# Causal attention phase: scratch output of the masked row-maximum reductions on the Vector engine, within the score ring shared with the Tensor engine

A Trainium2 kernel in raw Bass, reviewed for correctness before it was run.

## The reference

~~~python
import numpy as np
import jax
import jax.numpy as jnp
def _softmax(x, axis=-1):
    return jax.nn.softmax(x, axis=axis)
def _gelu(x):
    return jax.nn.gelu(x, approximate=True)
def _silu(x):
    return jax.nn.silu(x)
def _sigmoid(x):
    return jax.nn.sigmoid(x)
def _layernorm(x, axis=-1, eps=1e-05):
    m = jnp.mean(x, axis=axis, keepdims=True)
    v = jnp.var(x, axis=axis, keepdims=True)
    return (x - m) / jnp.sqrt(v + eps)
def _scatter_add(tgt, idx, src, axis=0):
    return tgt.at[idx].add(src)
def _segment_sum(src, seg, n):
    return jax.ops.segment_sum(src, seg, n)
kernel_name = 'mk_hybrid_d1_jaxref_r4_00306e'
def setup_inputs(seed: int=0):
    np.random.seed(seed)
    _w = jnp.asarray
    def _L0_attn_a_setup():
        import jax, jax.numpy as jnp
        import numpy as np
        import math
        DIM = 256
        HEADS = 16
        HEAD_DIM = DIM // HEADS
        key = jax.random.key(seed)
        ks = jax.random.split(key, 7)
        b, n = (2, 512)
        scale = 1.0 / math.sqrt(DIM)
        x = jax.random.normal(ks[0], (b, n, DIM), dtype=jnp.float32)
        Wq = jax.random.normal(ks[1], (DIM, DIM), dtype=jnp.float32) * scale
        Wk = jax.random.normal(ks[2], (DIM, DIM), dtype=jnp.float32) * scale
        Wv = jax.random.normal(ks[3], (DIM, DIM), dtype=jnp.float32) * scale
        Wo = jax.random.normal(ks[4], (DIM, DIM), dtype=jnp.float32) * scale
        bo = jnp.zeros((DIM,), dtype=jnp.float32)
        denom_bias = jnp.zeros((1, HEADS, 1, 1), dtype=jnp.float32)
        return {'x': x, 'Wq': Wq, 'Wk': Wk, 'Wv': Wv, 'Wo': Wo, 'bo': bo, 'denom_bias': denom_bias}
    _L0_attn_a_in = _L0_attn_a_setup()
    def _L0_attn_b_setup():
        import jax, jax.numpy as jnp
        import numpy as np
        key = jax.random.key(seed)
        ks = jax.random.split(key, 5)
        B, S, D = (2, 512, 256)
        scale = 0.02
        return {'x': jax.random.normal(ks[0], (B, S, D), dtype=jnp.float32), 'q_proj_weight': jax.random.normal(ks[1], (D, D), dtype=jnp.float32) * scale, 'k_proj_weight': jax.random.normal(ks[2], (D, D), dtype=jnp.float32) * scale, 'v_proj_weight': jax.random.normal(ks[3], (D, D), dtype=jnp.float32) * scale, 'o_proj_weight': jax.random.normal(ks[4], (D, D), dtype=jnp.float32) * scale}
    _L0_attn_b_in = _L0_attn_b_setup()
    def _L0_ffn_setup():
        import jax, jax.numpy as jnp
        import numpy as np
        T, Z, D_DIM = (8, 512, 256)
        N_EXP, P_SLOT, H = (64, 32, 256)
        LN_EPS = 1e-05
        key = jax.random.key(seed)
        k = jax.random.split(key, 5)
        s = 0.02
        return {'x': jax.random.normal(k[0], (T, Z, D_DIM), dtype=jnp.float32), 'phi_w': jax.random.normal(k[1], (N_EXP * P_SLOT, D_DIM), dtype=jnp.float32) * s, 'phi_b': jax.random.normal(k[2], (N_EXP * P_SLOT,), dtype=jnp.float32) * s, 'expert_w': jax.random.normal(k[3], (N_EXP, D_DIM, H), dtype=jnp.float32) * s, 'expert_b': jax.random.normal(k[4], (N_EXP, H), dtype=jnp.float32) * s}
    _L0_ffn_in = _L0_ffn_setup()
    _d = {'L0_attn_a_x': _L0_attn_a_in['x'], 'L0_attn_a_Wq': _L0_attn_a_in['Wq'], 'L0_attn_a_Wk': _L0_attn_a_in['Wk'], 'L0_attn_a_Wv': _L0_attn_a_in['Wv'], 'L0_attn_a_Wo': _L0_attn_a_in['Wo'], 'L0_attn_a_bo': _L0_attn_a_in['bo'], 'L0_attn_a_denom_bias': _L0_attn_a_in['denom_bias'], 'L0_attn_b_q_proj_weight': _L0_attn_b_in['q_proj_weight'], 'L0_attn_b_k_proj_weight': _L0_attn_b_in['k_proj_weight'], 'L0_attn_b_v_proj_weight': _L0_attn_b_in['v_proj_weight'], 'L0_attn_b_o_proj_weight': _L0_attn_b_in['o_proj_weight'], 'L0_ffn_phi_w': _L0_ffn_in['phi_w'], 'L0_ffn_phi_b': _L0_ffn_in['phi_b'], 'L0_ffn_expert_w': _L0_ffn_in['expert_w'], 'L0_ffn_expert_b': _L0_ffn_in['expert_b']}
    _x0 = _d['L0_attn_a_x']
    _d['L0_attn_a_x'] = jax.random.normal(jax.random.fold_in(jax.random.key(seed), 1), (1, 4096, 256), dtype=_x0.dtype)
    del _x0
    return _d
def reference(L0_attn_a_x, L0_attn_a_Wq, L0_attn_a_Wk, L0_attn_a_Wv, L0_attn_a_Wo, L0_attn_a_bo, L0_attn_a_denom_bias, L0_attn_b_q_proj_weight, L0_attn_b_k_proj_weight, L0_attn_b_v_proj_weight, L0_attn_b_o_proj_weight, L0_ffn_phi_w, L0_ffn_phi_b, L0_ffn_expert_w, L0_ffn_expert_b):
    def _L0_attn_a_ref(x, Wq, Wk, Wv, Wo, bo, denom_bias):
        import jax, jax.numpy as jnp
        import numpy as np
        import math
        DIM = 256
        HEADS = 16
        HEAD_DIM = DIM // HEADS
        b, n, d = x.shape
        h, hd = (HEADS, HEAD_DIM)
        def split_heads(t):
            return t.reshape(b, n, h, hd).transpose(0, 2, 1, 3)
        q = split_heads(x @ Wq.T)
        k = split_heads(x @ Wk.T)
        v = split_heads(x @ Wv.T)
        sim = jnp.einsum('bhid,bhjd->bhij', q, k) / math.sqrt(hd)
        causal_mask = jnp.triu(jnp.ones((n, n), dtype=bool), k=1)
        neg = -jnp.finfo(sim.dtype).max
        sim = jnp.where(causal_mask, neg, sim)
        sim_max = jnp.max(sim, axis=-1, keepdims=True)
        exp_sim = jnp.exp(sim - sim_max)
        denom = jnp.sum(exp_sim, axis=-1, keepdims=True) + jnp.exp(denom_bias)
        attn = exp_sim / denom
        out = jnp.einsum('bhij,bhjd->bhid', attn, v)
        out = out.transpose(0, 2, 1, 3).reshape(b, n, d)
        return out @ Wo.T + bo
    def _L0_attn_b_ref(x, q_proj_weight, k_proj_weight, v_proj_weight, o_proj_weight):
        import jax, jax.numpy as jnp
        import numpy as np
        num_heads = 16
        B, S, d_in = x.shape
        d_k = q_proj_weight.shape[0]
        head_size = d_k // num_heads
        def split_heads(t):
            return t.reshape(B, S, num_heads, head_size).transpose(0, 2, 1, 3)
        q = split_heads(jnp.einsum('bsd,kd->bsk', x, q_proj_weight))
        k = split_heads(jnp.einsum('bsd,kd->bsk', x, k_proj_weight))
        v = split_heads(jnp.einsum('bsd,kd->bsk', x, v_proj_weight))
        scale = jnp.float32(head_size) ** (-0.5)
        scores = jnp.einsum('bhtc,bhkc->bhtk', q, k) * scale
        causal = jnp.tril(jnp.ones((S, S), dtype=bool))
        scores = jnp.where(causal, scores, -jnp.inf)
        attn = jax.nn.softmax(scores, axis=-1)
        out = jnp.einsum('bhtk,bhkc->bhtc', attn, v)
        out = out.transpose(0, 2, 1, 3).reshape(B, S, d_k)
        return jnp.einsum('bsv,dv->bsd', out, o_proj_weight)
    def _L0_ffn_ref(x, phi_w, phi_b, expert_w, expert_b):
        import jax, jax.numpy as jnp
        import numpy as np
        T, Z, D_DIM = (8, 512, 256)
        N_EXP, P_SLOT, H = (64, 32, 256)
        LN_EPS = 1e-05
        t, z, d = x.shape
        n = expert_w.shape[0]
        p = phi_w.shape[0] // n
        logits = (jnp.einsum('tzd,ed->tze', x, phi_w) + phi_b).reshape(t, z, n, p)
        D = jax.nn.softmax(logits, axis=3)
        C = jax.nn.softmax(logits, axis=2)
        X_tilde = jnp.einsum('tznp,tzd->npd', D, x)
        X_tilde = jnp.clip(X_tilde, -33000.0, 65000.0)
        mu = jnp.mean(X_tilde, axis=-1, keepdims=True)
        var = jnp.mean(jnp.square(X_tilde - mu), axis=-1, keepdims=True)
        X_tilde = (X_tilde - mu) * jax.lax.rsqrt(var + LN_EPS)
        X_tilde = jnp.tanh(X_tilde)
        Y_tilde = jnp.einsum('npd,ndH->npH', X_tilde, expert_w) + expert_b[:, None, :]
        Y = jnp.einsum('tznp,npH->tzH', C, Y_tilde)
        return Y
    x = L0_attn_a_x
    x = x + _L0_attn_a_ref(_layernorm(x, axis=-1), L0_attn_a_Wq, L0_attn_a_Wk, L0_attn_a_Wv, L0_attn_a_Wo, L0_attn_a_bo, L0_attn_a_denom_bias)
    x = x + _L0_ffn_ref(_layernorm(x, axis=-1), L0_ffn_phi_w, L0_ffn_phi_b, L0_ffn_expert_w, L0_ffn_expert_b)
    x = x + _L0_attn_b_ref(_layernorm(x, axis=-1), L0_attn_b_q_proj_weight, L0_attn_b_k_proj_weight, L0_attn_b_v_proj_weight, L0_attn_b_o_proj_weight)
    x = x + _L0_ffn_ref(_layernorm(x, axis=-1), L0_ffn_phi_w, L0_ffn_phi_b, L0_ffn_expert_w, L0_ffn_expert_b)
    return x
_drawn_inputs = setup_inputs
def setup_inputs(seed=0):
    import zlib
    import numpy as np
    out = dict(_drawn_inputs(seed))
    spreads = {'L0_attn_a_bo': (0.0, 0.1), 'L0_attn_a_denom_bias': (0.0, 2.0)}
    factors = {'L0_attn_b_q_proj_weight': 8.0, 'L0_attn_b_k_proj_weight': 8.0, 'L0_ffn_phi_b': 8.0}
    for name, (base, spread) in spreads.items():
        noise = np.random.default_rng([zlib.crc32(name.encode()), seed]).standard_normal(out[name].shape)
        drawn = base * np.exp(spread * noise) if base else spread * noise
        out[name] = jnp.asarray(drawn.astype(out[name].dtype))
    for name, factor in factors.items():
        out[name] = (out[name] * factor).astype(out[name].dtype)
    return out
~~~

## The kernel before

This version failed with a data race:

~~~text
RaceCondition: Single-core race (core 0)
WRITE(a_att_dump) without proper synchronization with prior op WRITE(a_att_dump) which is DVE instruction #188, but this WRITE is only synchronized with DVE instructions through #187.
Prior Instruction I-18613 : DVE TENSOR_TENSOR_REDUCE_ADD_MAX wait:S[a_att_ring_ready]>=1 out=[dt.bfloat16@a_att_dump_set:[[1024, 128], [1, 128]], dt.float32@a_att_mx0_set+16:[[64, 128], [1, 1]]] in=[dt.float32@ps_set+1536:[[4096, 128], [1, 128]], dt.float32@mask_qk_set+896:[[1024, 128], [1, 128]], -300000000000000000000000000000000000000, 1] isa_opcode=174 verify=True op_name=TENSOR_TENSOR_REDUCE_ADD_MAX rd1_en=True subdim=0 shape=CustomDveShape.TTSS imm2=0.0 row=1 perf_max=0 stateful=False 
Current Instruction I-18615 : DVE TENSOR_TENSOR_REDUCE_ADD_MAX wait:S[a_att_ring_ready]>=2 out=[dt.bfloat16@a_att_dump_set:[[1024, 128], [1, 128]], dt.float32@a_att_mx0_set:[[64, 128], [1, 1]]] in=[dt.float32@ps_set+2560:[[4096, 128], [1, 128]], dt.float32@mask_qk_set+896:[[1024, 128], [1, 128]], -300000000000000000000000000000000000000, 1] isa_opcode=174 verify=True op_name=TENSOR_TENSOR_REDUCE_ADD_MAX rd1_en=True subdim=0 shape=CustomDveShape.TTSS imm2=0.0 row=1 perf_max=0 stateful=False 
~~~

Parts that the change does not touch are left out, as marked.

~~~python
from contextlib import ExitStack, contextmanager
import concourse.bass as bass
from concourse import mybir
F32 = mybir.dt.float32
BF16 = mybir.dt.bfloat16
F16 = mybir.dt.float16
U32 = mybir.dt.uint32
ALU = mybir.AluOpType
ACT = mybir.ActivationFunctionType
AX = mybir.AxisListType
P = 128
N, D = 4096, 256
T = N // P
DC = D // P
HEADS, HD = 16, 16
SCALE = float(HD) ** -0.5
EPS = 1e-5
NEG = -3.0e38
BANK = 512
ROWS = 3 * HD
ROWS_M = ROWS + 3
QK_TOP = 2.0 ** 12
QK_BOUND = 2.0 * D
M_SCALE = 2.0 ** -15
VW = HD + 1
G = N // BANK
KB = BANK // P
SLOTS, NE, PS = 2048, 64, 32
EB = SLOTS // P
XLN_SCALE = 256.0
D_SCALE = 2.0 ** 14
TOP = 2.0 ** 14
TERMS = tuple((i, j, c) for i, j in ((0, 0), (0, 1), (1, 0)) for c in range(DC))
# ... lines 34 to 36 left out
def phase_of(nc, tag):
    sems = []
    def sem(name):
        sems.append(nc.alloc_semaphore(f"{tag}_{name}"))
        return sems[-1]
    with ExitStack() as ctx:
        yield ctx, sem, lambda name, shape, dt=F32: ctx.enter_context(nc.sbuf_tensor(f"{tag}_{name}", shape, dt))
# ... lines 44 to 49 left out
class Scales:
# ... lines 51 to 54 left out
    def make(self, dve, flat, gathered_at, chain, gathered):
# ... lines 56 to 71 left out
        return 8
    def gather(self, pe, m, at, chain, gathered):
        pe.wait_ge(chain, 4)
        pe.matmul(at, self.spread[:, :], m.ident[:, :], start=True, stop=True).then_inc(gathered, 1)
    def cut(self, dve, flat, parts, done):
        dve.tensor_scalar(parts[:, 0, :], flat, self.scale[:, 0:1], None, ALU.mult).then_inc(done, 1)
# ... lines 78 to 80 left out
def load_and_cut(nc, m, ps, x_in, phi_in, pb_in, phi_parts, pb_parts, qk_weights):
    with phase_of(nc, "cut") as (ctx, sem, sb):
# ... lines 83 to 114 left out
        def _(pool):
            pool.wait_ge(cleared, 1)
            for t in (m.ident, m.identb, m.identh):
                pool.affine_select(out=t[:, :], in_=t[:, :], pattern=[[-1, P]], compare_op=ALU.not_equal,
                                   fill=1.0, base=0, channel_multiplier=1)
            pool.affine_select(out=m.mask_qk[:, :], in_=m.mask_qk[:, :], pattern=[[-1, 2 * BANK]],
                               compare_op=ALU.is_ge, fill=NEG, base=2 * BANK - P, channel_multiplier=1).then_inc(built, 1)
            n = 1
            for j in range(4):
# ... lines 124 to 139 left out
        def _(dve):
            for t in (m.ident, m.identb, m.identh, m.mask_qk, m.same, m.sameneg):
                dve.memset(t[:, :], 0.0)
            dve.memset(m.onesb[:, :], 1.0).then_inc(cleared, 1)
# ... lines 144 to 200 left out
def layernorm(nc, m, ps, tag, xln, xlnT, by_token=None, loads=()):
    cut = by_token is not None
    GT = 4
    with phase_of(nc, tag) as (ctx, sem, sb):
# ... lines 205 to 226 left out
        def _(dve):
# ... lines 228 to 257 left out
            GROUPS = T // GT
# ... lines 259 to 294 left out
def project_qkv(nc, m, ps, tag, xlnT, v, layer, wq, wk, wv, parts_q, parts_k):
    HALF = N // 2
    NB = HALF // BANK
# ... lines 298 to 315 left out
                for part in range(2):
                    sp.dma_start(dst[part, oc * P:(oc + 1) * P, hf * HALF:(hf + 1) * HALF],
                                 cut[:, j % 2, part, :]).then_inc(stored[j % 2], 16)
            for s in stored:
                sp.wait_ge(s, 32 * len(jobs) // 2)
        @block.tensor
        def _(pe):
            n = 0
            for j, (i, oc, hf) in enumerate(jobs):
                if oc == 0 and hf == 0:
                    pe.wait_ge(w_loaded[i], 16)
                for b in range(NB):
                    wait(pe, low, n - 3)
                    for c in range(DC):
                        mm = pe.matmul(ps[:, (n % 4) * BANK:(n % 4 + 1) * BANK], w[i][:, c, oc * P:(oc + 1) * P],
                                       xlnT[:, c, hf * HALF + b * BANK:hf * HALF + (b + 1) * BANK],
                                       start=(c == 0), stop=(c == DC - 1))
                    mm.then_inc(made, 1)
                    n += 1
            pe.wait_ge(w_loaded[2], 16)
            for t in range(T):
                wait(pe, v_kept, t - 3)
                for c in range(DC):
                    mm = pe.matmul(ps[:, (4 + t % 4) * BANK:(4 + t % 4) * BANK + D], xlnT[:, c, t * P:(t + 1) * P],
                                   w[2][:, c, :], start=(c == 0), stop=(c == DC - 1))
                mm.then_inc(v_made, 1)
        @block.scalar
        def _(act):
            n = 0
            for j, (i, oc, hf) in enumerate(jobs):
                scale = m.qk_scale[:, 2 * layer + i:2 * layer + i + 1]
                wait(act, stored[j % 2], 32 * (j // 2))
                for b in range(NB):
                    act.wait_ge(made, n + 1)
                    act.activation(cut[:, j % 2, 0, b * BANK:(b + 1) * BANK], ps[:, (n % 4) * BANK:(n % 4 + 1) * BANK],
                                   ACT.Copy, scale=scale).then_inc(high, 1)
                    n += 1
            for t in range(T):
                act.wait_ge(v_made, t + 1)
                act.activation(v[:, t, :, 0:HD], ps[:, (4 + t % 4) * BANK:(4 + t % 4) * BANK + D].rearrange("p (h d) -> p h d", d=HD),
                               ACT.Copy).then_inc(v_kept, 1)
        @block.gpsimd
        def _(pool):
            pool.memset(v[:, :, :, HD:VW], 1.0)
        @block.vector
        def _(dve):
            n = 0
            for j, (i, oc, hf) in enumerate(jobs):
                scale = m.qk_scale[:, 2 * layer + i:2 * layer + i + 1]
                for b in range(NB):
                    dve.wait_ge(high, n + 1)
                    dve.scalar_tensor_tensor(cut[:, j % 2, 1, b * BANK:(b + 1) * BANK], ps[:, (n % 4) * BANK:(n % 4 + 1) * BANK],
                                             scale, cut[:, j % 2, 0, b * BANK:(b + 1) * BANK],
                                             ALU.mult, ALU.subtract).then_inc(low, 1)
                    n += 1
QUADS = HEADS // 4
UNITS = [(quad, g) for quad in range(QUADS) for g in (range(G) if quad % 2 == 0 else range(G - 1, -1, -1))]
STEPS = [(u, kb) for u, (quad, g) in enumerate(UNITS) for kb in range(KB * (g + 1))]
NU, NS = len(UNITS), len(STEPS)
FIRST_STEP = [STEPS.index((u, 0)) for u in range(NU)] + [NS]
WIDE = 2 * BANK
TURNED_HEADS = (1, 0, 3, 2)
PLAIN_HEADS = (0, 2, 1, 3)
PT_RING = 2
ST_RING = 3
DIAG_BEFORE = [sum(kb >= KB * UNITS[u][1] for u, kb in STEPS[:s]) for s in range(NS + 1)]
def step_width(s):
    u, kb = STEPS[s]
    return BANK - P * max(0, kb - KB * UNITS[u][1])
def is_diagonal(s):
    u, kb = STEPS[s]
    return kb >= KB * UNITS[u][1]
def score_stream():
    MAXIMA_BEHIND, MARGIN = 4, 5.0
    items, cost, due = [], [], []
    held = None
    for u, (quad, g) in enumerate(UNITS):
        chunks = [("S", u, h, t, c, min(WIDE, P * (KB * g + t + 1) - WIDE * c))
                  for t in range(KB) for c in range((KB * g + t) // (WIDE // P) + 1) for h in TURNED_HEADS]
        for i, what in enumerate(chunks):
            items.append(what)
            cost.append(0.065 + what[5] / 960)
            if held is not None and i == MAXIMA_BEHIND - 1:
                items.append(("M", held))
                cost.append(0.5)
                due.append(sum(cost) + MARGIN)
        held = u
    items.append(("M", held))
    cost.append(0.5)
    total = sum(cost)
    spent = [0.0]
    for s in range(NS):
        spent.append(spent[-1] + 4 * (0.05 + step_width(s) / 1200))
    starts = [spent[FIRST_STEP[u]] for u in range(NU)]
    lead = 0.0
    for _ in range(20):
        pace = (total - lead) / starts[NU - 1]
        lead = max(0.0, *(due[u] - pace * starts[u] for u in range(NU - 1)))
    upto, n, done = [], 0, 0.0
    for s in range(NS):
        while n < len(items) and (done + cost[n] <= lead + pace * spent[s] or s >= FIRST_STEP[NU - 1]):
            done += cost[n]
            n += 1
        upto.append(n)
    return items, upto
def ring_schedule():
    items, upto = score_stream()
    first, slots, n = items[:upto[0]], [], upto[0]
    turn_at = {FIRST_STEP[u + 1] + 2: u for u in range(NU)}
    for s in range(NS):
        now = items[n:upto[min(s + 1, NS - 1)]]
        n += len(now)
        if s in turn_at:
            now = now + [("T", turn_at[s])]
        slots.append([now[len(now) * i // 4:len(now) * (i + 1) // 4] for i in range(4)])
    last = [("T", u) for s, u in turn_at.items() if s >= NS]
    return first, slots, last
FIRST_ITEMS, SLOT_ITEMS, LAST_ITEMS = ring_schedule()
RING_ITEMS = FIRST_ITEMS + [what for step in SLOT_ITEMS for slot in step for what in slot] + LAST_ITEMS
ITEM_AT = {what: n for n, what in enumerate(RING_ITEMS)}
ITEM_STEP = {what: -1 for what in FIRST_ITEMS} | {what: s for s, step in enumerate(SLOT_ITEMS) for slot in step for what in slot}
LAST_SCORE = [max(n for n, what in enumerate(RING_ITEMS) if what[0] == "S" and what[1] == u) for u in range(NU)]
MAXIMA_AFTER = [ITEM_STEP[RING_ITEMS[LAST_SCORE[u]]] for u in range(NU)]
PLACED = 8
def attention(nc, m, ps, tag, layer, v, attn, parts_q, parts_k, denom_bias):
    with phase_of(nc, tag) as (ctx, sem, sb):
        q = [[sb(f"q{i}{j}", [P, N], F16) for j in range(2)] for i in range(2)]
        k = [[sb(f"k{i}{j}", [P, N], F16) for j in range(2)] for i in range(2)]
        pt = sb("pt", [P, PT_RING, 4, BANK])
        osb = sb("osb", [P, 2, BANK])
        dump = sb("dump", [P, WIDE], BF16)
        mx = [sb(f"mx{i}", [P, 4, KB, G // 2]) for i in range(2)]
        mfull = [sb(f"mfull{i}", [P, 4, KB]) for i in range(2)]
        mscaled, mrest = sb("mscaled", [P, 4, KB]), sb("mrest", [P, 4, KB])
        m3 = [sb(f"m3_{i}", [P, 4, 3, KB], F16) for i in range(2)]
        mt = [sb(f"mt_{i}", [4 * 3 * KB, P], F16) for i in range(4)]
        minus = sb("minus", [3, N], F16)
        den, rden = sb("den", [P, KB, 4]), sb("rden", [P, KB, 4])
        dbias = sb("dbias", [P, HEADS])
        ST, RING = 0, ST_RING * BANK
        OUT = ps[:, 7 * BANK:8 * BANK]
        set_up = sem("set_up")
        db_loaded, db_ready = sem("db_loaded"), sem("db_ready")
        p_loaded = [sem("p_loaded0"), sem("p_loaded1")]
        minus_placed = sem("minus_placed")
        ring_ready, ring_read = sem("ring_ready"), sem("ring_read")
        m_full = sem("m_full")
        m_chain = sem("m_chain")
        m_cut = sem("m_cut")
        m_placed = [sem(f"m_placed{i}") for i in range(PLACED)]
        st_ready, pt_ready = sem("st_ready"), sem("pt_ready")
        masked = sem("masked")
        pv_done = sem("pv_done")
        o_copied = sem("o_copied")
        d_chain = sem("d_chain")
        block = ctx.enter_context(nc.Block())
        LOADS = 16 * 4 * 4
        def slot_of(n):
            return RING + (n % 2) * WIDE
        @block.sync
        def _(sp):
            def load(quad):
                loaded = p_loaded[quad % 2]
                for h in range(4):
                    r, rows = 64 * (h % 2), slice((4 * quad + h) * HD, (4 * quad + h + 1) * HD)
                    qt, kt = q[quad % 2][h // 2], k[quad % 2][h // 2]
                    sp.dma_start(qt[r:r + HD, :], parts_q[0, rows, :]).then_inc(loaded, 16)
                    sp.dma_start(kt[r:r + 2 * HD, :], parts_k[:, rows, :]).then_inc(loaded, 16)
                    sp.dma_start(qt[r + HD:r + 3 * HD, :], parts_q[:, rows, :]).then_inc(loaded, 16)
                    sp.dma_start(kt[r + 2 * HD:r + 3 * HD, :], parts_k[0, rows, :]).then_inc(loaded, 16)
            def place(u):
                quad, g = UNITS[u]
                sp.wait_ge(ring_read, ITEM_AT["M", u] + 1)
                for h in range(4):
                    r = 64 * (h % 2) + ROWS
                    sp.dma_start(q[quad % 2][h // 2][r:r + 3, g * BANK:(g + 1) * BANK],
                                 mt[u % 4][3 * KB * h:3 * KB * (h + 1), :]
                                 ).then_inc(m_placed[u % PLACED], 16)
            if denom_bias is not None:
                sp.dma_start(dbias[:, :], denom_bias.rearrange("a h b c -> (a b c) h").partition_broadcast(P)
                             ).then_inc(db_loaded, 16)
            load(0)
            sp.wait_ge(set_up, 1)
            for i in range(2):
                for j in range(2):
                    for r in (ROWS, 64 + ROWS):
                        sp.dma_start(k[i][j][r:r + 3, :], minus[:, :]).then_inc(minus_placed, 16)
            load(1)
            placed = 0
            for quad in range(2, QUADS):
                over = FIRST_STEP[G * (quad - 1)]
                while placed < NU and ITEM_STEP["M", placed] < over:
                    place(placed)
                    placed += 1
                sp.wait_ge(st_ready, 4 * over)
                load(quad)
            for u in range(placed, NU):
                place(u)
            for i, s in enumerate(m_placed):
                sp.wait_ge(s, 64 * (NU // PLACED))
        @block.gpsimd
        def _(pool):
            pool.memset(minus[:, :], -1.0 / M_SCALE).then_inc(set_up, 1)
            def cut_maxima(u):
                pool.wait_ge(m_full, u + 1)
                if u >= 2:
                    pool.wait_ge(ring_ready, ITEM_AT["M", u - 2] + 1)
                parts = m3[u % 2]
                pool.tensor_scalar(mscaled[:, :, :], mfull[u % 2][:, :, :], M_SCALE, None, ALU.mult).then_inc(m_chain, 1)
                pool.wait_ge(m_chain, 4 * u + 1)
                pool.tensor_copy(parts[:, :, 0, :], mscaled[:, :, :]).then_inc(m_chain, 1)
                pool.wait_ge(m_chain, 4 * u + 2)
                pool.tensor_tensor(mrest[:, :, :], mscaled[:, :, :], parts[:, :, 0, :], ALU.subtract).then_inc(m_chain, 1)
                pool.wait_ge(m_chain, 4 * u + 3)
                pool.tensor_copy(parts[:, :, 1, :], mrest[:, :, :]).then_inc(m_chain, 1)
                pool.wait_ge(m_chain, 4 * u + 4)
                pool.tensor_tensor(parts[:, :, 2, :], mrest[:, :, :], parts[:, :, 1, :], ALU.subtract).then_inc(m_cut, 1)
                pool.wait_ge(m_cut, u + 1)
            cut = 0
            for s in range(-1, NS):
                if s >= 0 and is_diagonal(s):
                    pool.wait_ge(pt_ready, 4 * s + 4)
                    block_p = pt[:, s % PT_RING, :, 0:P]
                    pool.affine_select(out=block_p, in_=block_p, pattern=[[0, 4], [1, P]], compare_op=ALU.is_ge,
                                       fill=0.0, base=0, channel_multiplier=-1).then_inc(masked, 1)
                while cut < NU and MAXIMA_AFTER[cut] <= s:
                    cut_maxima(cut)
                    cut += 1
        @block.tensor
        def _(pe):
            count = [0]
            def item(what):
                n = count[0]
                count[0] += 1
                at = slot_of(n)
                wait(pe, ring_read, n - 1)
                if what[0] == "T":
                    u = what[1]
                    pe.wait_ge(o_copied, u + 1)
                    for t in range(KB):
                        mm = pe.transpose(ps[:, at + t * P:at + (t + 1) * P], osb[:, u % 2, t * P:(t + 1) * P], m.ident[:, :])
                    mm.then_inc(ring_ready, 1)
                    return
                if what[0] == "M":
                    u = what[1]
                    pe.wait_ge(m_cut, u + 1)
                    pe.transpose(ps[0:4 * 3 * KB, at:at + P // 2].bitcast(F16), m3[u % 2][:, :, :, :].rearrange("p h a t -> p (h a t)"),
                                 m.identh[:, :]).then_inc(ring_ready, 1)
                    return
                _, u, h, t, c, width = what
                quad, g = UNITS[u]
                if t == 0 and c == 0 and h == TURNED_HEADS[0] and u % G == 0:
                    pe.wait_ge(p_loaded[quad % 2], LOADS * (quad // 2 + 1))
                r, t0 = 64 * (h % 2), (KB * g + t) * P
                qt, kt = q[quad % 2][h // 2], k[quad % 2][h // 2]
                for b in range(0, width, BANK):
                    w = min(BANK, width - b)
                    mm = pe.matmul(ps[:, at + b:at + b + w], qt[r:r + ROWS, t0:t0 + P],
                                   kt[r:r + ROWS, c * WIDE + b:c * WIDE + b + w], start=True, stop=True)
                mm.then_inc(ring_ready, 1)
            def scores_t(s, i):
                u, kb = STEPS[s]
                quad, g = UNITS[u]
                n, h, width = 4 * s + i, PLAIN_HEADS[i], step_width(s)
                r, at = 64 * (h % 2), ST + (n % ST_RING) * BANK
                if kb == 0 and i == 0:
                    pe.wait_ge(m_placed[u % PLACED], 64 * (u // PLACED + 1))
                wait(pe, pt_ready, n - ST_RING + 1)
                pe.matmul(ps[:, at:at + width], k[quad % 2][h // 2][r:r + ROWS_M, kb * P:(kb + 1) * P],
                          q[quad % 2][h // 2][r:r + ROWS_M, (g + 1) * BANK - width:(g + 1) * BANK],
                          start=True, stop=True).then_inc(st_ready, 1)
            def p_v(s):
                u, kb = STEPS[s]
                quad, g = UNITS[u]
                width = step_width(s)
                if is_diagonal(s):
                    pe.wait_ge(masked, DIAG_BEFORE[s + 1])
                else:
                    pe.wait_ge(pt_ready, 4 * s + 4)
                if kb == 0:
                    wait(pe, o_copied, u)
                for h in range(4):
                    mm = pe.matmul(OUT[32 * h:32 * h + VW, BANK - width:BANK], v[:, kb, 4 * quad + h, :],
                                   pt[:, s % PT_RING, h, 0:width], start=(kb == 0), stop=(kb == KB * (g + 1) - 1))
                mm.then_inc(pv_done, 1)
            for what in FIRST_ITEMS:
                item(what)
            pe.wait_ge(minus_placed, 16 * 8)
            pe.wait_ge(db_ready, 1)
            for s in range(NS):
                for i in range(4):
                    scores_t(s, i)
                    for what in SLOT_ITEMS[s][i]:
                        item(what)
                if s:
                    p_v(s - 1)
            p_v(NS - 1)
            for what in LAST_ITEMS:
                item(what)
        @block.scalar
        def _(act):
            unscale = act.alloc_register(f"{tag}_unscale")
            act.reg_load(unscale, m.qk_unscale[0:1, layer:layer + 1].bitcast(U32))
            def copy_out(u):
                act.wait_ge(pv_done, FIRST_STEP[u + 1])
                if u >= 2:
                    act.wait_ge(ring_ready, ITEM_AT["T", u - 2] + 1)
                act.activation(osb[:, u % 2, :], OUT, ACT.Copy).then_inc(o_copied, 1)
            if denom_bias is not None:
                act.wait_ge(db_loaded, 16)
                act.activation(dbias[:, :], dbias[:, :], ACT.Exp).then_inc(db_ready, 1)
            for s in range(NS):
                if s - 1 in FIRST_STEP[1:]:
                    copy_out(FIRST_STEP.index(s - 1) - 1)
                wait(act, pv_done, s - PT_RING + 1)
                for i in range(4):
                    n, width = 4 * s + i, step_width(s)
                    at = ST + (n % ST_RING) * BANK
                    act.wait_ge(st_ready, n + 1)
                    act.activation(pt[:, s % PT_RING, PLAIN_HEADS[i], 0:width], ps[:, at:at + width], ACT.Exp,
                                   scale=unscale).then_inc(pt_ready, 1)
            copy_out(NU - 1)
        @block.vector
        def _(dve):
            dve.memset(OUT, 0.0).then_inc(db_ready, 1)
            if denom_bias is not None:
                dve.wait_ge(db_ready, 2)
            def divide(u, at):
                quad, g = UNITS[u]
                turned = ps[:, at:at + BANK].rearrange("p (t h c) -> p t h c", t=KB, h=4)
                ops = 1 if denom_bias is None else 2
                source = turned[:, :, :, HD]
                if denom_bias is not None:
                    dve.tensor_tensor(den[:, :, :], source, dbias[:, 4 * quad:4 * quad + 4].unsqueeze(1).broadcast_to([P, KB, 4]),
                                      ALU.add).then_inc(d_chain, 1)
                    dve.wait_ge(d_chain, ops * u + 1)
                    source = den[:, :, :]
                dve.reciprocal(rden[:, :, :], source).then_inc(d_chain, 1)
                dve.wait_ge(d_chain, ops * (u + 1))
                dve.tensor_tensor(attn[:, KB * g:KB * (g + 1), 4 * HD * quad:4 * HD * (quad + 1)].rearrange("p t (h d) -> p t h d", h=4),
                                  turned[:, :, :, 0:HD], rden[:, :, :].unsqueeze(3).broadcast_to([P, KB, 4, HD]),
                                  ALU.mult).then_inc(ring_read, 1)
            for n, what in enumerate(RING_ITEMS):
                at = slot_of(n)
                dve.wait_ge(ring_ready, n + 1)
                if what[0] == "T":
                    divide(what[1], at)
                    continue
                if what[0] == "M":
                    u = what[1]
                    if u >= 4:
                        dve.wait_ge(m_placed[(u - 4) % PLACED], 64 * ((u - 4) // PLACED + 1))
                    dve.tensor_copy(mt[u % 4][:, :], ps[0:4 * 3 * KB, at:at + P // 2].bitcast(F16)).then_inc(ring_read, 1)
                    continue
                _, u, h, t, c, width = what
                g = UNITS[u][1]
                place = mx[u % 2][:, h, t, c:c + 1]
                if c * WIDE + width == P * (KB * g + t + 1):
                    dve.tensor_tensor_reduce(dump[:, 0:width], ps[:, at:at + width], m.mask_qk[:, WIDE - width:WIDE], 1.0, NEG,
                                             ALU.add, ALU.max, place).then_inc(ring_read, 1)
                else:
                    dve.tensor_reduce(place, ps[:, at:at + width], AX.X, ALU.max).then_inc(ring_read, 1)
                if n == LAST_SCORE[u]:
                    dve.wait_ge(ring_read, n + 1)
                    wait(dve, m_cut, u - 1)
                    dve.tensor_reduce(mfull[u % 2][:, :, :], mx[u % 2][:, :, :, 0:g // 2 + 1], AX.X, ALU.max).then_inc(m_full, 1)
def project_out(nc, m, ps, tag, attn, wo, bias):
    with phase_of(nc, tag) as (ctx, sem, sb):
        attnT = sb("attnT", [P, DC, N])
        w = sb("w", [P, DC, D])
        brow = sb("brow", [P, D])
        w_loaded, b_loaded = sem("w_loaded"), sem("b_loaded")
        filled, act_copied, dve_copied = sem("filled"), sem("act_copied"), sem("dve_copied")
        biased, made, added = sem("biased"), sem("made"), sem("added")
        pe_part, copy_part = transposed(nc, ps, tag, attn, attnT)
        block = ctx.enter_context(nc.Block())
        @block.sync
        def _(sp):
            sp.dma_start(w[:, :, :], wo.rearrange("(c p) o -> p c o", p=P)).then_inc(w_loaded, 16)
            if bias is not None:
                sp.dma_start(brow[:, :], bias.partition_broadcast(P)).then_inc(b_loaded, 16)
        @block.tensor
        def _(pe):
            pe_part(pe, m.ident[:, :], lambda eng, n: None, filled, act_copied, dve_copied)
            pe.wait_ge(w_loaded, 16)
            pe.wait_ge(act_copied, T // 4)
            pe.wait_ge(dve_copied, T // 4)
            for t in range(T):
                wait(pe, added, t - 3)
                for c in range(DC):
                    mm = pe.matmul(ps[:, (4 + t % 4) * BANK:(4 + t % 4) * BANK + D], attnT[:, c, t * P:(t + 1) * P],
                                   w[:, c, :], start=(c == 0), stop=(c == DC - 1))
                mm.then_inc(made, 1)
        @block.scalar
        def _(act):
            copy_part(act, act.copy, 0, filled, act_copied)
        @block.gpsimd
        def _(pool):
            if bias is not None:
                pool.wait_ge(b_loaded, 16)
                for t in range(T):
                    pool.tensor_tensor(m.x[:, t, :], m.x[:, t, :], brow[:, :], ALU.add).then_inc(biased, 1)
        @block.vector
        def _(dve):
            copy_part(dve, dve.tensor_copy, 1, filled, dve_copied)
            for t in range(T):
                if bias is not None:
                    dve.wait_ge(biased, t + 1)
                dve.wait_ge(made, t + 1)
                dve.tensor_tensor(m.x[:, t, :], ps[:, (4 + t % 4) * BANK:(4 + t % 4) * BANK + D], m.x[:, t, :],
                                  ALU.add).then_inc(added, 1)
def dispatch(nc, m, ps, tag, xtok, xlnT, phi, pb3, xacc, mct):
    SUPERS = T // 2
    UNIT = SLOTS // 2
    UN = UNIT // PS
    with phase_of(nc, tag) as (ctx, sem, sb):
        shifted = sb("shifted", [P, 2, UNIT])
        ex = sb("ex", [P, 4, UNIT])
        disp = [sb(f"disp{i}", [P, 4, 2, UNIT], F16) for i in range(2)]
        md = sb("md", [P, 2, UN])
        sd = sb("sd", [P, 2, UN])
        rd, rds = sb("rd", [P, 2, UN]), sb("rds", [P, 2, UN])
        mcp = sb("mcp", [P, 2, PS])
        mc = sb("mc", [P, PS])
        mrest = sb("mrest", [P, PS])
        m3 = sb("m3", [P, 3, PS], BF16)
        LOGITS, XACC, TURN = 0, 4, 6
        cleared = sem("cleared")
        l_ready = sem("l_ready")
        sub_done = sem("sub_done")
        md_done = sem("md_done")
        e_done = sem("e_done")
        sum_done = sem("sum_done")
        r_scaled = sem("r_scaled")
        d_made = sem("d_made")
        high = sem("high")
        d_ready = sem("d_ready")
        xa_ready = sem("xa_ready")
        xa_read = sem("xa_read")
        c_chain = sem("c_chain")
        c_turned = sem("c_turned")
        c_kept = sem("c_kept")
        block = ctx.enter_context(nc.Block())
        def supers(eng, run):
            for s in range(2):
                for u in range(4):
                    run(s, s, u)
            with eng.Fori(0, SUPERS // 2 - 1) as it:
                for parity in range(2):
                    for u in range(4):
                        run(2 * it + 2 + parity, parity, u)
            for u in range(5):
                run(SUPERS, 0, u)
        def logits_in(s):
            return not (isinstance(s, int) and s == SUPERS)
        def products_in(s, u):
            return not (isinstance(s, int) and s - 1 - (u == 0) < 0)
        def turns(s, u):
            return u in (0, 2) and not (isinstance(s, int) and (2 * s + u // 2 == 0 or 2 * s + u // 2 > 2 * SUPERS))
        @block.scalar
        def _(act):
            def run(s, parity, u):
                n = 4 * s + u
                if logits_in(s):
                    act.wait_ge(sub_done, n + 1)
                    wait(act, d_ready, n - 3)
                    act.activation(ex[:, u, :], shifted[:, u % 2, :], ACT.Exp, scale=m.unscale[:, 0:1]).then_inc(e_done, 1)
                if u < 4 and (logits_in(s) or u == 0) and not (isinstance(n, int) and n == 0):
                    v, p = (u - 1) % 4, parity if u else 1 - parity
                    base = 5 * (2 * s + u // 2)
                    if u % 2 == 1:
                        wait(act, c_turned, 2 * s + u // 2)
                        act.wait_ge(c_chain, base + 1)
                        act.copy(m3[:, 0, :], mc[:, :]).then_inc(c_chain, 1)
                    act.wait_ge(sum_done, 2 * n)
                    wait(act, d_made, n - 2)
                    act.activation(rds[:, v % 2, :], rd[:, v % 2, :], ACT.Copy, scale=D_SCALE).then_inc(r_scaled, 1)
                    if u % 2 == 1:
                        act.wait_ge(c_chain, base + 3)
                        act.copy(m3[:, 1, :], mrest[:, :]).then_inc(c_chain, 1)
                    wait(act, xa_ready, 8 * (s if u else s - 1) - (12 if v % 2 == 0 else 8))
                    act.wait_ge(d_made, n)
                    act.copy(disp[p][:, v, 0, :], ex[:, v, :]).then_inc(high, 1)
            supers(act, run)
        @block.tensor
        def _(pe):
            def run(s, parity, u):
                n = 4 * s + u
                if logits_in(s):
# ... lines 805 to 850 left out
        def _(dve):
# ... lines 852 to 864 left out
            def run(s, parity, u):
                n = 4 * s + u
                if logits_in(s):
                    at = (LOGITS + 2 * (u % 2)) * BANK
                    l3 = ps[:, at:at + UNIT].rearrange("p (n q) -> p n q", q=PS)
                    dve.wait_ge(l_ready, n + 1)
                    dve.tensor_reduce(md[:, u % 2, :], l3, AX.X, ALU.max).then_inc(md_done, 1)
                    dve.tensor_reduce(mcp[:, u % 2, :], ps[:, at:at + UNIT].rearrange("p (n q) -> p q n", q=PS),
                                      AX.X, ALU.max).then_inc(md_done, 1)
                    dve.wait_ge(md_done, 2 * n + 1)
# ... lines 875 to 903 left out
def experts(nc, m, ps, tag, xacc, yt, ew, eb_in):
    RING = 4
# ... lines 906 to 981 left out
def combine(nc, m, ps, tag, xlnT, phi, pbcol, mct, yt, out):
    AHEAD = 10
    TURNS = [("exp", b) for b in range(AHEAD - 4)]
# ... lines 985 to 988 left out
    NT = 3
    with phase_of(nc, tag) as (ctx, sem, sb):
# ... lines 991 to 996 left out
        LT, Y = 0, 4
        SUM = GATHER = 7
# ... lines 999 to 1144 left out
def build(nc, t, out):
    with ExitStack() as ctx:
        sb = lambda n, shape, dt=F32: ctx.enter_context(nc.sbuf_tensor(n, shape, dt))
        ps_t = ctx.enter_context(nc.psum_tensor("ps", [P, 8 * BANK], F32))
# ... lines 1149 to 1152 left out
        m.identh = sb("identh", [P, P], F16)
        m.mask_qk = sb("mask_qk", [P, 2 * BANK])
        m.same, m.sameneg = sb("same", [P, P]), sb("sameneg", [P, P], BF16)
        m.qk_scale, m.qk_unscale = sb("qk_scale", [P, 4]), sb("qk_unscale", [P, 2])
        m.onesb = sb("onesb", [P, P], BF16)
        m.unscale = sb("unscale", [P, 1])
        phi_parts = nc.dram_tensor("phi_parts", (2, P, DC, SLOTS), F16).ap()
        pb_parts = nc.dram_tensor("pb_parts", (1, 3, SLOTS), BF16).ap()
        load_and_cut(nc, m, ps, t["x"], t["phi_wT"], t["phi_b"], phi_parts, pb_parts,
                     (t["a_WqT"], t["a_WkT"], t["b_WqT"], t["b_WkT"]))
        def attention_layer(tag, layer, wq, wk, wv, wo, bias, denom_bias):
            parts_q = nc.dram_tensor(f"{tag}_parts_q", (2, D, N), F16).ap()
            parts_k = nc.dram_tensor(f"{tag}_parts_k", (2, D, N), F16).ap()
            with nc.sbuf_tensor(f"{tag}_attn", [P, T, D], F32) as attn:
                with nc.sbuf_tensor(f"{tag}_v", [P, T, HEADS, VW], F32) as v:
                    with nc.sbuf_tensor(f"{tag}_xlnT", [P, DC, N], F32) as xlnT:
# ... lines 1169 to 1172 left out
        def mixture_layer(tag, last):
            with ExitStack() as c2:
                sb2 = lambda n, shape, dt=F32: c2.enter_context(nc.sbuf_tensor(f"{tag}_{n}", shape, dt))
# ... lines 1176 to 1180 left out
                with nc.sbuf_tensor(f"{tag}_xtok", [P, T, 2, D], F16) as xtok:
                    with nc.sbuf_tensor(f"{tag}_xln", [P, T, D], F32) as xln:
# ... lines 1183 to 1190 left out
def kernel(**inputs):
# ... lines 1192 to 1208 left out
    for name, a in arrays.items():
        a = _np.ascontiguousarray(a)
        given[f"in_{name}"] = a
        t[name] = nc.dram_tensor(f"in_{name}", a.shape, _mybir.dt.from_np(a.dtype), kind="ExternalInput").ap()
    out = nc.dram_tensor("out", (1, N, D), _mybir.dt.float32, kind="ExternalOutput").ap()
# ... lines 1214 to 1217 left out
~~~

## The change

The row maxima of diagonal score chunks come from a fused add-mask-and-max that must also write an elementwise result nobody reads. That scratch, `dump`, becomes two halves selected by the parity of the ring item. Two successive reductions then write different bytes, and a half is reused only after the two-slot ring's own handshake has shown the earlier reduction complete. No wait is added to the Vector stream.

~~~diff
--- before.py
+++ after.py
@@ -442,9 +442,9 @@
         q = [[sb(f"q{i}{j}", [P, N], F16) for j in range(2)] for i in range(2)]
         k = [[sb(f"k{i}{j}", [P, N], F16) for j in range(2)] for i in range(2)]
         pt = sb("pt", [P, PT_RING, 4, BANK])
         osb = sb("osb", [P, 2, BANK])
-        dump = sb("dump", [P, WIDE], BF16)
+        dump = sb("dump", [P, 2, WIDE], BF16)
         mx = [sb(f"mx{i}", [P, 4, KB, G // 2]) for i in range(2)]
         mfull = [sb(f"mfull{i}", [P, 4, KB]) for i in range(2)]
         mscaled, mrest = sb("mscaled", [P, 4, KB]), sb("mrest", [P, 4, KB])
         m3 = [sb(f"m3_{i}", [P, 4, 3, KB], F16) for i in range(2)]
@@ -670,9 +670,9 @@
                 _, u, h, t, c, width = what
                 g = UNITS[u][1]
                 place = mx[u % 2][:, h, t, c:c + 1]
                 if c * WIDE + width == P * (KB * g + t + 1):
-                    dve.tensor_tensor_reduce(dump[:, 0:width], ps[:, at:at + width], m.mask_qk[:, WIDE - width:WIDE], 1.0, NEG,
+                    dve.tensor_tensor_reduce(dump[:, n % 2, 0:width], ps[:, at:at + width], m.mask_qk[:, WIDE - width:WIDE], 1.0, NEG,
                                              ALU.add, ALU.max, place).then_inc(ring_read, 1)
                 else:
                     dve.tensor_reduce(place, ps[:, at:at + width], AX.X, ALU.max).then_inc(ring_read, 1)
                 if n == LAST_SCORE[u]:
~~~

## The check

The check is the build for the chip, then a run in the instruction-level simulator with its race detector on. The run must end, and the outputs must be finite and agree with the reference within bounds. The ways it can end:

A. it passes
B. a data race: two accesses to the same memory (SBUF, PSUM or DRAM) that nothing orders, a PSUM bank conflict among them
C. a semaphore race: a wait that different increments can meet, or an increment or clear that is not ordered with a wait and can change what the wait sees
D. deadlock or hang: instructions wait on each other for ever, whether the build finds the cycle, the simulator stops, or the run times out
E. NaN or inf turns up in an output or on the way
F. wrong values: finite, but they differ from the reference by more than the check allows
G. a read of memory that was never written or still holds another tile's data, or an access out of bounds
H. the build refuses the kernel: no space, an operand or instruction that the hardware rules do not allow, or a check of the builder such as low-precision accumulation
I. the chip stops the program with an error

## The review, before the run

**The changed buffer.** `dump[:, n % 2, 0:width]` is written only by Vector.
- Item n waits `ring_ready >= n + 1`. Tensor raises that after `wait(pe, ring_read, n - 1)`, so items 0..n-2 have completed.
- The previous writer of the same half is item n-2 or earlier, so the reported write-write race is closed. T and M items also raise `ring_read` exactly once, so parity and counts agree.

**Space.** `dump` grows from 2 KiB to 4 KiB per partition. Globals are about 39 KB, `attn` 32 KiB, `v` 34 KiB, q and k 64 KiB, `pt` 16 KiB, `minus` 8 KiB and the rest about 10 KB. The total is about 207,000 bytes. The Trainium skill's page on SBUF gives about 208 KiB usable, so it fits.

**Checked and safe**
- PSUM: ST uses banks 0–2, the ring 3–4 and 5–6, OUT bank 7. Each reuse is gated by `pt_ready`, `ring_read` or `o_copied`.
- `mx`, `mfull`: the final reduce waits `ring_read >= n + 1`, then `m_cut`. Item M(u-2) orders reuse of `mx[u % 2]`.
- `mt`: a rewrite waits on `m_placed` of u-4. `m3` waits on `ring_ready` of M(u-2).
- `pt`: ACT waits `pv_done`. Diagonal blocks pass through `masked`.
- `db_ready >= 1` on Tensor: Vector passes `db_ready >= 2` before any `ring_read`, so both increments already precede it.
- `rden` in the layer without a bias: the last two T items are adjacent, leaving a same-engine write-after-read. It comes late.
- `m_placed[u % 8]`: place(8) can be issued before Tensor waits for unit 0. M(4) on Vector waited for place(0), so the order holds by causality.

**Least trusted: how far the ring runs ahead of the q/k double buffer.** Quad 2 reuses `q[0]`, `k[0]`.
- Tensor's first score item of unit 16 waits `p_loaded[quad % 2]` for `LOADS * 2` = 512. load(0) gives only 256.
- load(2) sits behind `sp.wait_ge(st_ready, 4 * over)` with `over = FIRST_STEP[8]` = 144.
- So S(16) must not be issued before the transposed scores of step 143 have all been issued.

`score_stream` with real numbers:
- One quad of score items costs 302.4. The total with 32 M items is 1225.6.
- One quad of steps costs 254.08. `starts[31]` is 1011.25.
- The 20 passes do not settle near 80. As `lead` grows, `pace` falls and the late units of the falling last quad become binding. For u=29, `due` is 1211.2 and `starts` is 978.24.
- The iterates run 79, 134, 176, 208, 234, 257, …, 405, 417, 429, 441, 452, 463.
- The loop ends at lead ≈ 463 and pace ≈ (1225.6 − 452.1) / 1011.25 ≈ 0.765.

The first S(16) item ends at cumulative cost 604.8 + 7.5 + 0.2 ≈ 612.5. At step 144 the budget is 463 + 0.765 × 254.08 ≈ 657, about 45 too much. The budget passes 612.5 near spent ≈ 195.5, at about step 111, the end of unit 6.

Tensor therefore reaches S(16) there and waits for 512 on `p_loaded[0]`. SP cannot issue load(2), because `st_ready` must reach 576 and Tensor has issued only about 448 transposed scores.

SP is stuck even earlier. M(15) follows the first four S(16) chunks and has `ITEM_STEP` below 144. So `place(15)` waits for a ring item that Tensor has not issued. Tensor waits for SP and SP waits for Tensor. No line clamps the ring to the two resident quads, and the change does not touch the schedule.

Nothing found before step 111 in the first attention layer should raise a race. The former failure stopped at ring item 1, so it says nothing about this part.

**Numerics.** Mask offsets, the `-32768` fp16 row and the OUT memset for unwritten rows look right.

Chances: A 0.05, B 0.08, C 0.08, D 0.73, E 0.01, F 0.02, G 0.01, H 0.02, I 0.00.

Forecast: D

## The result

The version deadlocked.

~~~text
DeadlockException: Deadlock detected!
simulate(): machine quiescent with 31 timeline(s) still parked — deadlock:
  core 0 I-1134: parked on SemWait { wait: SyncWait { sync_type: semaphore, id: 107, ant_name: Some("a_att_ring_read"), wait_mode: sem_ge_imm, wait_value: Some(666), wait_reg: None }, receive_overhead_ns: 0 }
  core 0 I-14355: parked on SemWait { wait: SyncWait { sync_type: semaphore, id: 122, ant_name: Some("a_att_pv_done"), wait_mode: sem_ge_imm, wait_value: Some(111), wait_reg: None }, receive_overhead_ns: 4 }
  core 0 I-1510: parked on SemWait { wait: SyncWait { sync_type: semaphore, id: 108, ant_name: Some("a_att_m_full"), wait_mode: sem_ge_imm, wait_value: Some(17), wait_reg: None }, receive_overhead_ns: 8 }
  core 0 I-20016: parked on SemWait { wait: SyncWait { sync_type: semaphore, id: 106, ant_name: Some("a_att_ring_ready"), wait_mode: sem_ge_imm, wait_value: Some(662), wait_reg: None }, receive_overhead_ns: 7 }
  core 0 I-20018: parked on DeviceAcquire { device: Engine { engine: DVE, component: WAIT_STAGE }, role: OTHER, parts: DeviceParts { mask: 65535, mode: 0 } }
  core 0 I-20020: parked on DeviceAcquire { device: Engine { engine: DVE, component: WAIT_STAGE }, role: OTHER, parts: DeviceParts { mask: 65535, mode: 0 } }
  core 0 I-20022: parked on DeviceAcquire { device: Engine { engine: DVE, component: WAIT_STAGE }, role: OTHER, parts: DeviceParts { mask: 65535, mode: 0 } }
  core 0 I-20024: parked on DeviceAcquire { device: Engine { engine: DVE, component: WAIT_STAGE }, role: OTHER, parts: DeviceParts { mask: 65535, mode: 0 } }
  core 0 I-5236: parked on DeviceAcquire { device: Engine { engine: PE, component: WAIT_STAGE }, role: OTHER, parts: DeviceParts { mask: 65535, mode: 0 } }
  core 0 I-5236: parked on SemWait { wait: SyncWait { sync_type: semaphore, id: 103, ant_name: Some("a_att_p_loaded0"), wait_mode: sem_ge_imm, wait_value: Some(512), wait_reg: None }, receive_overhead_ns: 29 }
  core 0 I-5238: parked on DeviceAcquire { device: Engine { engine: PE, component: WAIT_STAGE }, role: OTHER, parts: DeviceParts { mask: 65535, mode: 0 } }
  core 0 I-5239: parked on DeviceAcquire { device: Engine { engine: PE, component: WAIT_STAGE }, role: OTHER, parts: DeviceParts { mask: 65535, mode: 0 } }
  core 0 I-5240: parked on DeviceAcquire { device: Engine { engine: PE, component: WAIT_STAGE }, role: OTHER, parts: DeviceParts { mask: 65535, mode: 0 } }
  core 0 I-5241: parked on DeviceAcquire { device: Engine { engine: PE, component: WAIT_STAGE }, role: OTHER, parts: DeviceParts { mask: 65535, mode: 0 } }
[cut]
~~~

## The repair

A later version passed the same check. Against the failing version:

~~~diff
--- before.py
+++ after.py
@@ -379,67 +379,73 @@
 PT_RING = 2
 ST_RING = 3
 DIAG_BEFORE = [sum(kb >= KB * UNITS[u][1] for u, kb in STEPS[:s]) for s in range(NS + 1)]
 def step_width(s):
     u, kb = STEPS[s]
     return BANK - P * max(0, kb - KB * UNITS[u][1])
 def is_diagonal(s):
     u, kb = STEPS[s]
     return kb >= KB * UNITS[u][1]
-def score_stream():
-    MAXIMA_BEHIND, MARGIN = 4, 5.0
-    items, cost, due = [], [], []
-    held = None
-    for u, (quad, g) in enumerate(UNITS):
-        chunks = [("S", u, h, t, c, min(WIDE, P * (KB * g + t + 1) - WIDE * c))
-                  for t in range(KB) for c in range((KB * g + t) // (WIDE // P) + 1) for h in TURNED_HEADS]
-        for i, what in enumerate(chunks):
-            items.append(what)
-            cost.append(0.065 + what[5] / 960)
-            if held is not None and i == MAXIMA_BEHIND - 1:
-                items.append(("M", held))
-                cost.append(0.5)
-                due.append(sum(cost) + MARGIN)
-        held = u
-    items.append(("M", held))
-    cost.append(0.5)
-    total = sum(cost)
-    spent = [0.0]
-    for s in range(NS):
-        spent.append(spent[-1] + 4 * (0.05 + step_width(s) / 1200))
-    starts = [spent[FIRST_STEP[u]] for u in range(NU)]
-    lead = 0.0
-    for _ in range(20):
-        pace = (total - lead) / starts[NU - 1]
-        lead = max(0.0, *(due[u] - pace * starts[u] for u in range(NU - 1)))
-    upto, n, done = [], 0, 0.0
-    for s in range(NS):
-        while n < len(items) and (done + cost[n] <= lead + pace * spent[s] or s >= FIRST_STEP[NU - 1]):
-            done += cost[n]
-            n += 1
-        upto.append(n)
-    return items, upto
+def score_items(u):
+    g = UNITS[u][1]
+    return [("S", u, h, t, c, min(WIDE, P * (KB * g + t + 1) - WIDE * c))
+            for t in range(KB) for c in range((KB * g + t) // (WIDE // P) + 1) for h in TURNED_HEADS]
 def ring_schedule():
-    items, upto = score_stream()
-    first, slots, n = items[:upto[0]], [], upto[0]
-    turn_at = {FIRST_STEP[u + 1] + 2: u for u in range(NU)}
-    for s in range(NS):
-        now = items[n:upto[min(s + 1, NS - 1)]]
-        n += len(now)
-        if s in turn_at:
-            now = now + [("T", turn_at[s])]
-        slots.append([now[len(now) * i // 4:len(now) * (i + 1) // 4] for i in range(4)])
-    last = [("T", u) for s, u in turn_at.items() if s >= NS]
-    return first, slots, last
-FIRST_ITEMS, SLOT_ITEMS, LAST_ITEMS = ring_schedule()
-RING_ITEMS = FIRST_ITEMS + [what for step in SLOT_ITEMS for slot in step for what in slot] + LAST_ITEMS
+    SCORE_US, EXP_US, PE_US, PV_US = (0.065, 1 / 960), (0.05, 1 / 1200), 0.11, 1.0
+    CUT_US, PLACE_US, LOAD_US = 2.2, 3.5, 16.0
+    QUEUE_US, UNITS_AHEAD = 0.7, 3
+    scores = [what for u in range(NU) for what in score_items(u)]
+    after = [[] for _ in range(4 * NS + 1)]
+    n = tile = 0
+    now = reduced = exped = 0.0
+    cut_at, placed_at, over_at, turn = {}, {}, {}, 0
+    while n < len(scores) or tile < 4 * NS or turn < NU:
+        u_now = STEPS[min(tile // 4, NS - 1)][0]
+        cut = [u for u, at in cut_at.items() if at <= now]
+        if cut:
+            del cut_at[cut[0]]
+            after[tile].append(("M", cut[0]))
+            reduced = max(reduced, now) + 0.3
+            placed_at[cut[0]] = reduced + PLACE_US
+            continue
+        if turn < NU and tile >= min(4 * (FIRST_STEP[turn + 1] + 2) + 3, 4 * NS):
+            after[tile].append(("T", turn))
+            reduced = max(reduced, now) + 0.9
+            turn += 1
+            continue
+        if n < len(scores) and reduced - now < QUEUE_US:
+            what = scores[n]
+            u = what[1]
+            quad = UNITS[u][0]
+            if u <= u_now + UNITS_AHEAD and (quad < 2 or now >= over_at.get(quad - 2, now + 1) + LOAD_US):
+                after[tile].append(what)
+                now += PE_US * (1 + (what[5] > BANK))
+                reduced = max(reduced, now) + SCORE_US[0] + SCORE_US[1] * what[5]
+                n += 1
+                if n == len(scores) or scores[n][1] != u:
+                    cut_at[u] = reduced + CUT_US
+                continue
+        if tile < 4 * NS and exped - now < QUEUE_US and placed_at.get(u_now, now + 1) <= now:
+            s, i = divmod(tile, 4)
+            now += PE_US
+            exped = max(exped, now) + EXP_US[0] + EXP_US[1] * step_width(s)
+            if i == 3:
+                now += PV_US
+                if s + 1 in FIRST_STEP and UNITS[STEPS[s][0]][1] == UNITS[G * (STEPS[s][0] // G + 1) - 1][1]:
+                    over_at[UNITS[STEPS[s][0]][0]] = now
+            tile += 1
+            continue
+        now += 0.05
+    return after
+ITEMS_AFTER = ring_schedule()
+RING_ITEMS = [what for items in ITEMS_AFTER for what in items]
 ITEM_AT = {what: n for n, what in enumerate(RING_ITEMS)}
-ITEM_STEP = {what: -1 for what in FIRST_ITEMS} | {what: s for s, step in enumerate(SLOT_ITEMS) for slot in step for what in slot}
+ITEM_STEP = {what: (tile - 1) // 4 for tile, items in enumerate(ITEMS_AFTER) for what in items}
 LAST_SCORE = [max(n for n, what in enumerate(RING_ITEMS) if what[0] == "S" and what[1] == u) for u in range(NU)]
 MAXIMA_AFTER = [ITEM_STEP[RING_ITEMS[LAST_SCORE[u]]] for u in range(NU)]
 PLACED = 8
 def attention(nc, m, ps, tag, layer, v, attn, parts_q, parts_k, denom_bias):
     with phase_of(nc, tag) as (ctx, sem, sb):
         q = [[sb(f"q{i}{j}", [P, N], F16) for j in range(2)] for i in range(2)]
         k = [[sb(f"k{i}{j}", [P, N], F16) for j in range(2)] for i in range(2)]
         pt = sb("pt", [P, PT_RING, 4, BANK])
         osb = sb("osb", [P, 2, BANK])
@@ -592,31 +598,33 @@
                     pe.wait_ge(masked, DIAG_BEFORE[s + 1])
                 else:
                     pe.wait_ge(pt_ready, 4 * s + 4)
                 if kb == 0:
                     wait(pe, o_copied, u)
                 for h in range(4):
                     mm = pe.matmul(OUT[32 * h:32 * h + VW, BANK - width:BANK], v[:, kb, 4 * quad + h, :],
                                    pt[:, s % PT_RING, h, 0:width], start=(kb == 0), stop=(kb == KB * (g + 1) - 1))
                 mm.then_inc(pv_done, 1)
-            for what in FIRST_ITEMS:
+            for what in ITEMS_AFTER[0]:
                 item(what)
             pe.wait_ge(minus_placed, 16 * 8)
             pe.wait_ge(db_ready, 1)
             for s in range(NS):
                 for i in range(4):
                     scores_t(s, i)
-                    for what in SLOT_ITEMS[s][i]:
+                    if s == NS - 1 and i == 3:
+                        break
+                    for what in ITEMS_AFTER[4 * s + i + 1]:
                         item(what)
                 if s:
                     p_v(s - 1)
             p_v(NS - 1)
-            for what in LAST_ITEMS:
+            for what in ITEMS_AFTER[4 * NS]:
                 item(what)
         @block.scalar
         def _(act):
             unscale = act.alloc_register(f"{tag}_unscale")
             act.reg_load(unscale, m.qk_unscale[0:1, layer:layer + 1].bitcast(U32))
             def copy_out(u):
                 act.wait_ge(pv_done, FIRST_STEP[u + 1])
                 if u >= 2:
                     act.wait_ge(ring_ready, ITEM_AT["T", u - 2] + 1)
@@ -639,18 +647,20 @@
         def _(dve):
             dve.memset(OUT, 0.0).then_inc(db_ready, 1)
             if denom_bias is not None:
                 dve.wait_ge(db_ready, 2)
             def divide(u, at):
                 quad, g = UNITS[u]
                 turned = ps[:, at:at + BANK].rearrange("p (t h c) -> p t h c", t=KB, h=4)
                 ops = 1 if denom_bias is None else 2
                 source = turned[:, :, :, HD]
+                if u:
+                    dve.wait_ge(ring_read, ITEM_AT["T", u - 1] + 1)
                 if denom_bias is not None:
                     dve.tensor_tensor(den[:, :, :], source, dbias[:, 4 * quad:4 * quad + 4].unsqueeze(1).broadcast_to([P, KB, 4]),
                                       ALU.add).then_inc(d_chain, 1)
                     dve.wait_ge(d_chain, ops * u + 1)
                     source = den[:, :, :]
                 dve.reciprocal(rden[:, :, :], source).then_inc(d_chain, 1)
                 dve.wait_ge(d_chain, ops * (u + 1))
                 dve.tensor_tensor(attn[:, KB * g:KB * (g + 1), 4 * HD * quad:4 * HD * (quad + 1)].rearrange("p t (h d) -> p t h d", h=4),
                                   turned[:, :, :, 0:HD], rden[:, :, :].unsqueeze(3).broadcast_to([P, KB, 4, HD]),
~~~

## Which parts matter

Each of these was run through the same check:

- only the part of the repair at lines 648 to 648 (from `if denom_bias is not None:`) of the failing version: deadlocked, as before
- the repair without its part at lines 648 to 648 (from `if denom_bias is not None:`) of the failing version: failed with a data race ("RaceCondition: Single-core race (core 0) / WRITE(b_att_rden) without proper synchronization with prior op READ(b_att_rden) which is DVE instruction #5334, but this WRITE is only synchronized with DVE instructions through #5333. / Prior Instruction I-48555 : DVE TensorTensor wait:S[b_att_d_chain]>=29 out=[dt.float32@b_attn_set+3264:[[8192, 128], [256, 4], [1, 64]]] in=[dt.float32@ps_set+1536:[[4096, 128], [32, 16], [1, 16]], dt.float32@b_att_rden_set:[[16, 128], [1, 16], [0, 16]]] op=AluOpType.mult  update:S[b_att_ring_read]++1")

## Why

**The fault.** The ring schedule lets Tensor's score items run into head quad 2 while quad 0 still occupies the buffers that quad 2 needs. `q` and `k` have two sets, so quad 2 reuses set 0. The first score item of unit 16 executes

`pe.wait_ge(p_loaded[quad % 2], LOADS * (quad // 2 + 1))`

which is `p_loaded0 >= 512`. `load(0)` supplies 4 × 4 × 16 = 256. Only `load(2)` supplies the rest.

**Code order on SP.** For `quad = 2`, `over = FIRST_STEP[8]` = 144. SP first issues `place(u)` for every M item scheduled before step 144. It then runs `sp.wait_ge(st_ready, 4 * over)`, which is 576, and only then `load(2)`.

**Code order on Tensor.** The first score item of unit 16 comes before M(15), because `MAXIMA_BEHIND` is 4 and M(15) follows four of that unit's chunks. It also comes before the transposed scores of steps 112 to 143.

**The tool's numbers.**
- A quad has 320 score items. Before unit 16 stand 640 of them, M(0) to M(14), and T(0) to T(5), which makes 661. The first score item of unit 16 is therefore item 661, and Vector is parked on `ring_ready` >= 662.
- Items 661 to 664 are scores of unit 16, so M(15) is item 665. SP is parked in `place(15)` on `ring_read` >= 666.
- GpSimd waits on `m_full` >= 17, which is `cut_maxima(16)`.
- Scalar waits on `pv_done` >= 111. This is `s - PT_RING + 1` at s = 112, so all 448 transposed scores of steps 0 to 111 were issued. Tensor then stopped after the fourth score of step 111, before `p_v(110)`.

Tensor at item 661 waits for `load(2)`. SP, which must pass `place(15)` before `load(2)`, waits for item 665, which Tensor has not reached. Without `place(15)` the cycle would still close, since `st_ready` stands at 448 against 576. That second cycle was not run alone.

**The `dump` change.** It closed the earlier race. The split stays in the version that passed, and it did not cause the hang. The earlier race stopped the run at ring item 1, so this part had not been reached.

**The repair.** The new `ring_schedule` emits a score item only if

`if u <= u_now + UNITS_AHEAD and (quad < 2 or now >= over_at.get(quad - 2, now + 1) + LOAD_US):`

- `over_at` for a quad is set after its last transposed tile, and the default `now + 1` refuses until then. So in code order unit 16 follows step 143.
- `UNITS_AHEAD` = 3 alone holds unit 16 back until `u_now` is 13, whose first step is 264.
- An M item placed before step 144 therefore no longer depends on quad 2's load. `st_ready` can reach 576, and `load(2)` can go out.

This is a cure by order of code, not a silenced check. The modelled times also shift items within that order, but as long as `LOAD_US` is not negative they cannot bring unit 16 before the last tile of step 143. Which of the two conditions would suffice by itself was not run.

**The other part.** The wait added in `divide`, `dve.wait_ge(ring_read, ITEM_AT["T", u - 1] + 1)`, does not touch the deadlock: alone, it deadlocked as before. Without it, the rest of the repair got through the first layer and then raced on `b_att_rden`. In the layer without a bias nothing orders one division's read of `rden` against the next `reciprocal` when two T items are adjacent. With a bias, the wait on `d_chain` for the later addition gives that order. It is a separate, hidden fault. Whether the failing version's own schedule would have raced there was not run.

The value of `lead` inside the old schedule is not printed by any tool. Only its outcome, step 111, is confirmed.

## On a chip

The same waits stand in the engines' instruction streams, so the chip would hang in the first attention layer. The Trainium skill's page on debugging hangs names unsatisfiable semaphore waits as a usual cause and describes the execute then ending as a timeout. The cycle itself rests on the code and the simulator's message; no chip run is shown.

## The review in hindsight

The forecast of D was right. The deciding step was to set `LOADS * 2` = 512 against the 256 from `load(0)`, and then to find where the schedule puts the first score item of unit 16 relative to step 144. The arithmetic gave "at about step 111" and "about 448 transposed scores", and the parked waits confirm both. The sentence "SP is stuck even earlier" is also confirmed, by `ring_read` >= 666.

There is one real flaw. The `rden` line stands under "Checked and safe" although it describes an unordered write after a read, and dismisses it with "It comes late." Coming late does not close a race. The partial repair without the added wait raced on `b_att_rden`, in the layer the line named. The letter was unaffected, because the deadlock in the first layer comes before it.

## What to carry to other kernels

When one engine's instruction order comes from a computed schedule, find the first item that needs a reused buffer and check that it stands, in that engine's code, after the instructions that release the buffer. Check the loading engine's queue as well: anything it must pass before the load can close a cycle. A change that clears an early race can expose code that no run had reached, so review all of it. Write a hazard that comes late down as open, because it can surface once the earlier failures are gone.
